# A change to a kernel

A Trainium2 kernel in raw Bass. Each change is traced through the code before it is run; then its result is given, and at the end why.

## The inputs

The reference program's inputs, by name, type and shape:

~~~text
L0_attn_x: float32 [4, 512, 128]
L0_attn_W_qkv: float32 [4, 128, 3072]
L0_attn_W_r: float32 [4, 128, 1024]
L0_attn_W_o: float32 [4, 1024, 128]
L0_attn_u: float32 [16, 64]
L0_attn_v: float32 [16, 64]
L0_attn_ln1_g: float32 [4, 128]
L0_attn_ln1_b: float32 [4, 128]
L0_attn_W_ff1: float32 [4, 128, 512]
L0_attn_b_ff1: float32 [4, 512]
L0_attn_W_ff2: float32 [4, 512, 128]
L0_attn_b_ff2: float32 [4, 128]
L0_attn_ln2_g: float32 [4, 128]
L0_attn_ln2_b: float32 [4, 128]
L0_ffn_gate_wi: float32 [128, 512]
L0_ffn_gate_bi: float32 [512]
L0_ffn_gate_wo: float32 [512, 128]
L0_ffn_gate_bo: float32 [128]
L0_ffn_exp_wi: float32 [8, 128, 512]
L0_ffn_exp_bi: float32 [8, 512]
L0_ffn_exp_wo: float32 [8, 512, 128]
L0_ffn_exp_bo: float32 [8, 128]
L0_c: float32 [4, 128]
L0_wmod: float32 [128, 768]
~~~

## The kernel

This version passes the check below. Parts that the changes do not touch are left out, as marked.

~~~python
from contextlib import ExitStack
import numpy as np
import concourse.bass as bass
from concourse import mybir
F32 = mybir.dt.float32
U32 = mybir.dt.uint32
ALU = mybir.AluOpType
ACT = mybir.ActivationFunctionType
AX_X = mybir.AxisListType.X
P = 128
EPS = 1e-5
SELU_SCALE = 1.0507009873554805
SELU_ALPHA = 1.6732632423543772
# ... lines 14 to 19 stand in the diff
    L, _, QKV = wqkv_d.shape
    HD = QKV // 3
    DH = 64
    PAIRS = HD // P
    DF = wf1_d.shape[2]
    FT = DF // P
    E = ewi_d.shape[0]
    KT = S // P
    NT = B * KT
# ... lines 29 to 38 stand in the diff
            return ctx.enter_context(nc.sbuf_tensor(name, shape, dt))
        def ps(name):
            return ctx.enter_context(nc.psum_tensor(name, [P, 512], F32))
# ... lines 42 to 49 stand in the diff
        CE = sb("CE", [P, B])
        CB = sb("CB", [P, B, P])
        WM = sb("WM", [P, 6 * D])
        WQKV = sb("WQKV", [P, QKV])
        WR = sb("WR", [P, HD])
        WO = sb("WO", [P, PAIRS, D])
        WF1 = sb("WF1", [P, DF])
        WF2 = sb("WF2", [P, FT, D])
        BF1 = sb("BF1", [P, FT])
        LN = sb("LN", [P, LNP, D])
        U = sb("U", [P, PAIRS])
        V_ = sb("V_", [P, PAIRS])
        RT = sb("RT", [P, S])
        ident = sb("ident", [P, P])
        Q = sb("Q", [P, 2, 2, S])
        K = sb("K", [P, 2 * PAIRS, S])
        VV = sb("VV", [P, 2, KT, P])
        PR = sb("PR", [P, 4, S])
        PT = sb("PT", [P, 2, 2, KT, S])
        VEC = sb("VEC", [P, PAIRS, S])
        F = sb("F", [P, FT, S])
        Y = sb("Y", [P, KT, D])
        Z = sb("Z", [P, KT, D])
        YT = sb("YT", [P, S])
# ... lines 74 to 80 stand in the diff
        ST = sb("ST", [P, NT, 6])
        MV = sb("MV", [P, NT, 2])
        VE = sb("VE", [P, NT])
        RS = sb("RS", [P, NT])
        HALF = sb("HALF", [P, NT])
# ... lines 86 to 88 left out
        EWO = VEC[:, :, :].rearrange("p a b -> p (a b)").rearrange("p (e f d) -> p e f d", e=E, f=FT)
        HID = PT[:, 0].rearrange("p a b c -> p (a b c)").rearrange("p (s f n) -> p s f n", s=2, f=FT)
        EX = PR
        RL = F
        ACC = Z
        TOP = sb("TOP", [P, KT, 8])
        TIX = sb("TIX", [P, KT, 8], U32)
        TIF = sb("TIF", [P, KT, 8])
        W12 = sb("W12", [P, KT, 2, E])
        WS = sb("WS", [P, KT, 2])
        WG = sb("WG", [P, KT, E])
        IOTA = sb("IOTA", [P, E])
        SB = [ps(f"SB{i}") for i in range(3)]
        TB = [ps(f"TB{i}") for i in range(2)]
        PVB = ps("PVB")
        PJ = [ps(f"PJ{i}") for i in range(2)]
        FB = [SB[0], SB[1], SB[2], PVB]
        ld_x, ld_c, ld_k, ld_moe, ld_ewo = (sem(n) for n in ("ld_x", "ld_c", "ld_k", "ld_moe", "ld_ewo"))
        ld_q = sem("ld_q")
        ld_o = sem("ld_o")
        ident_ok = sem("ident_ok")
        dve_ok = sem("dve_ok")
# ... lines 111 to 126 stand in the diff
            xt = x_d.rearrange("b (t p) d -> p (b t) d", p=P)
            ot = out_d.rearrange("b (t p) d -> p b t d", p=P)
            sp.dma_start(X[:, :].rearrange("p (t d) -> p t d", d=D), xt).then_inc(ld_x, 16)
            sp.dma_start(CT[:, :], c_d).then_inc(ld_c, 16)
            sp.dma_start(WM[:, :], wmod_d).then_inc(ld_c, 16)
            def load_q(l):
                sp.dma_start(WR[:, :], wr_d[l]).then_inc(ld_q, 16)
                sp.dma_start(WQKV[:, :], wqkv_d[l]).then_inc(ld_q, 16)
            def load_o(l):
                sp.dma_start(WO[:, :, :], wo_d[l].rearrange("(a p) d -> p a d", p=P)).then_inc(ld_o, 16)
                sp.dma_start(WF1[:, :], wf1_d[l]).then_inc(ld_o, 16)
                sp.dma_start(WF2[:, :, :], wf2_d[l].rearrange("(a p) d -> p a d", p=P)).then_inc(ld_o, 16)
                sp.dma_start(BF1[:, :], bf1_d[l]).then_inc(ld_o, 16)
                for n, row in enumerate((ln1g_d, ln1b_d, ln2g_d, ln2b_d)):
# ... lines 141 to 162 stand in the diff
                sp.wait_ge(fin_ok, g + 1)
                sp.dma_start(ot[:, g], X[:, g * S:(g + 1) * S].rearrange("p (t d) -> p t d", d=D)).then_inc(st_out, 16)
            sp.wait_ge(st_out, 16 * B)
        @block.gpsimd
        def _(pool):
            nc.gpsimd.memset(ident[:, :], 0.0).then_inc(ident_ok, 1)
            pool.wait_ge(ident_ok, 1)
            nc.gpsimd.affine_select(out=ident[:, :], in_=ident[:, :], compare_op=ALU.not_equal, fill=1.0, base=0,
                                    pattern=[[-1, P]], channel_multiplier=1).then_inc(ident_ok, 1)
            nc.gpsimd.iota(IOTA[:, :], [[1, E]], base=0, channel_multiplier=0,
# ... lines 173 to 175 left out
            def rstd(n, tiles):
                pool.wait_ge(var_ok, n)
                nc.gpsimd.tensor_tensor(RS[:, 0:tiles], VE[:, 0:tiles], HALF[:, 0:tiles], ALU.pow).then_inc(rstd_ok, 1)
            rstd(1, NT)
            with pool.Fori(0, L * B) as it:
                tiles = pool.snap(it * STEPS)
                for t in range(STEPS):
# ... lines 183 to 191 stand in the diff
                    wait_alone(pool, ee_ok, tiles + (j + 1))
                    e = EX[:, j % 4, :]
                    nc.gpsimd.tensor_scalar(e, e, 1.0, -1.0, ALU.min, ALU.add).then_inc(et_ok, 1)
        @block.scalar
        def _(act):
# ... lines 197 to 262 stand in the diff
                    u, f = divmod(j, FT)
                    bias = GBI[:, f:f + 1] if u == 0 else EBI[:, u - 1, f:f + 1]
                    act.wait_ge(e1_ok, tiles + (j + 1))
                    if j >= 4:
                        act.wait_ge(eh_ok, tiles + (j - 3))
                    nc.scalar.activation(EX[:, j % 4, :], FB[j % 4][:, :], ACT.Exp, bias=bias).then_inc(ee_ok, 1)
        @block.vector
        def _(dve):
            v = nc.vector
            def norm_stats(src, tiles, link, n):
                for t in range(tiles):
                    last = v.bn_stats(ST[:, t, :], src[:, t * D:(t + 1) * D])
                link(last)
                for t in range(tiles):
                    last = v.bn_aggr(MV[:, t, :], ST[:, t, :])
                link(last)
                v.tensor_scalar(VE[:, 0:tiles], MV[:, 0:tiles, 1], EPS, None, ALU.add).then_inc(var_ok, 1)
                wait_alone(dve, rstd_ok, n)
            def normalise(dst, src, tiles, link):
                for t in range(tiles):
                    last = v.tensor_scalar(dst[:, t * D:(t + 1) * D], src[:, t * D:(t + 1) * D], MV[:, t, 0:1],
                                           RS[:, t:t + 1], ALU.subtract, ALU.mult)
                link(last)
            def row(ap):
                return ap.unsqueeze(1).to_broadcast([P, KT, D])
            def tk(ap):
                return ap.rearrange("p (t d) -> p t d", d=D)
            def chain(base):
                n = [0]
                def link(ins):
                    n[0] += 1
                    ins.then_inc(dve_ok, 1)
                    if isinstance(base, int):
                        dve.wait_ge(dve_ok, base + n[0])
                    else:
                        wait_alone(dve, dve_ok, base + n[0])
                return link, n
            link, n0 = chain(0)
            dve.wait_ge(exp_c, 1)
            link(v.tensor_scalar(CE[:, :], CE[:, :], 1.0, None, ALU.add))
            link(v.reciprocal(CE[:, :], CE[:, :]))
            link(v.tensor_tensor(CE[:, :], CE[:, :], CT[:, :], ALU.mult))
            v.tensor_copy(CB[:, :, :], CE[:, :].unsqueeze(2).to_broadcast([P, B, P])).then_inc(cb_ok, 1)
            dve.wait_ge(ld_k, 48)
            v.tensor_scalar(U[:, :], U[:, :], QS, None, ALU.mult)
            v.tensor_scalar(V_[:, :], V_[:, :], QS, None, ALU.mult).then_inc(uv_ok, 1)
            def take_mod(n):
                for b in range(B):
                    dve.wait_ge(mod_ok, n * B + b + 1)
                    last = v.tensor_copy(MOD[:, b, :], PJ[b % 2][:, 0:3 * D])
                    last.then_inc(mod_in, 1)
                dve.wait_ge(mod_in, (n + 1) * B)
            def modulated(n, link):
                norm_stats(X, NT, link, n)
                normalise(H, X, NT, link)
                for b in range(B):
                    h = tk(H[:, b * S:(b + 1) * S])
                    last = v.scalar_tensor_tensor(out=h, in0=row(MOD[:, b, D:2 * D]), scalar=1.0, in1=h,
                                                  op0=ALU.add, op1=ALU.mult)
                link(last)
                for b in range(B):
                    h = tk(H[:, b * S:(b + 1) * S])
                    v.tensor_tensor(h, h, row(MOD[:, b, 0:D]), ALU.add).then_inc(norm_ok, 1)
            def take_transposed(n):
                for b in range(B):
                    dve.wait_ge(tr_ok, n * B + b + 1)
                    v.tensor_copy(HT[:, b * S:(b + 1) * S], TB[b % 2][:, :]).then_inc(tr_in, 1)
            def signed_gate(link):
                g = MOD[:, :, 2 * D:3 * D]
                a, s = tk(Y[:, :, :].rearrange("p a b -> p (a b)")), tk(Z[:, :, :].rearrange("p a b -> p (a b)"))
                link(v.scalar_tensor_tensor(out=a, in0=g, scalar=-1.0, in1=g, op0=ALU.mult, op1=ALU.max))
                link(v.tensor_scalar(a, a, 0.25, None, ALU.max))
                link(v.tensor_scalar(s, g, 0.0, 2.0, ALU.is_ge, ALU.mult))
                link(v.scalar_tensor_tensor(out=g, in0=s, scalar=-1.0, in1=a, op0=ALU.add, op1=ALU.mult))
            take_mod(0)
            dve.wait_ge(ld_x, 16)
# ... lines 339 to 355 stand in the diff
                    def take_pt(t):
                        p, r = divmod(t, TPP)
                        h, q = divmod(r, KT)
                        dve.wait_ge(pt_ok, tiles + (t + 1))
                        if p >= 2 and r == 0:
                            dve.wait_ge(pv_ok, it * PAIRS + (p - 1))
                        v.tensor_copy(PT[:, p % 2, h, :, q * P:(q + 1) * P],
                                      TB[t % 2][:, :].rearrange("p (t d) -> p t d", d=P)).then_inc(pt_in, 1)
                    for t in range(STEPS):
                        if t >= 1:
                            reciprocal(t - 1)
                        dve.wait_ge(score_ok, tiles + (t + 1))
                        v.tensor_reduce(NMX[:, t % 8:t % 8 + 1], SB[t % 3][:, :], AX_X, ALU.max, negate=True
# ... lines 369 to 412 stand in the diff
            GLINKS = 8 + UNITS - 1
            with dve.Fori(0, B) as g:
                tiles = dve.snap(g * TILES)
                links = dve.snap(g * GLINKS + before2)
                link, n3 = chain(links)
                def positive(j):
                    u, f = divmod(j, FT)
                    bias = GBI[:, f:f + 1] if u == 0 else EBI[:, u - 1, f:f + 1]
                    dve.wait_ge(ee_ok, tiles + (j + 1))
                    v.tensor_scalar(RL[:, j % 4, :], FB[j % 4][:, :], bias, 0.0, ALU.add, ALU.max).then_inc(er_ok, 1)
                def selu(j):
                    u, f = divmod(j, FT)
# ... lines 425 to 428 left out
                    v.scalar_tensor_tensor(out=HID[:, u % 2, f, :], in0=EX[:, j % 4, :], scalar=SELU_ALPHA,
                                           in1=RL[:, j % 4, :], op0=ALU.mult, op1=ALU.add).then_inc(eh_ok, 1)
                def top2():
                    for t in range(KT):
                        last = v.max(TOP[:, t, :], Y[:, t, :])
                    link(last)
                    for t in range(KT):
                        last = v.max_index(TIX[:, t, :], TOP[:, t, :], Y[:, t, :])
# ... lines 437 to 441 left out
                    for t in range(KT):
                        for k in range(2):
                            last = v.tensor_scalar(W12[:, t, k, :], IOTA[:, :], TIF[:, t, k:k + 1], TOP[:, t, k:k + 1],
# ... lines 445 to 447 left out
                def take_out(u):
                    dve.wait_ge(e2_ok, g * UNITS + (u + 1))
                    bias = GBO[:, :] if u == 0 else EBO[:, u - 1, :]
                    ins = v.scalar_tensor_tensor(out=y, in0=tk(PJ[u % 2][:, :]), scalar=SELU_SCALE, in1=row(bias),
                                                 op0=ALU.mult, op1=ALU.add)
                    ins.then_inc(ey_ok, 1)
# ... lines 454 to 457 left out
                    for t in range(KT):
# ... lines 459 to 461 left out
                        else:
                            last = v.scalar_tensor_tensor(out=ACC[:, t, :], in0=Y[:, t, :], scalar=w,
# ... lines 464 to 476 left out
                v.tensor_tensor(x, x, ACC[:, :, :].rearrange("p a b -> p (a b)"), ALU.add).then_inc(fin_ok, 1)
                assert n3[0] == GLINKS, n3
        @block.tensor
        def _(pe):
            mm = nc.tensor.matmul
            def mod_rows(n):
                for b in range(B):
# ... lines 484 to 486 left out
                    mm(PJ[b % 2][:, 0:3 * D], CB[:, b, :], WM[:, n * 3 * D:(n + 1) * 3 * D], start=True, stop=True
                       ).then_inc(mod_ok, 1)
            def transposes(bank, src, done):
                for t in range(KT):
                    last = nc.tensor.transpose(bank[:, t * P:(t + 1) * P], src[:, t * P:(t + 1) * P], ident[:, :])
                last.then_inc(done, 1)
            def transpose_all(n):
                for b in range(B):
                    pe.wait_ge(norm_ok, n * B + b + 1)
                    if b >= 2:
                        pe.wait_ge(tr_in, n * B + b - 1)
                    transposes(TB[b % 2], H[:, b * S:(b + 1) * S], tr_ok)
            pe.wait_ge(cb_ok, 1)
            pe.wait_ge(ld_c, 32)
# ... lines 501 to 538 stand in the diff
                           ).then_inc(score_ok, 1)
                    def turn(t):
                        pe.wait_ge(prob_ok, tiles + (t + 1))
                        if t >= 2:
                            pe.wait_ge(pt_in, tiles + (t - 1))
# ... lines 544 to 600 stand in the diff
                def hidden(u):
                    for f in range(FT):
                        j = u * FT + f
                        if j >= 4:
                            pe.wait_ge(er_ok, tiles + (j - 3))
                        w = GWI[:, f * P:(f + 1) * P] if u == 0 else EWI[:, u - 1, f * P:(f + 1) * P]
                        mm(FB[j % 4][:, :], w, HT[:, bass.ts(g, S)], start=True, stop=True).then_inc(e1_ok, 1)
                def second(u):
                    pe.wait_ge(eh_ok, tiles + (u + 1) * FT)
                    if u >= 2:
                        pe.wait_ge(ey_ok, g * UNITS + (u - 1))
                    for q in range(KT):
                        for f in range(FT):
                            w = GWO[:, f, :] if u == 0 else EWO[:, u - 1, f, :]
                            last = mm(PJ[u % 2][:, q * P:(q + 1) * P], HID[:, u % 2, f, q * P:(q + 1) * P], w,
                                      start=(f == 0), stop=(f == FT - 1))
                    last.then_inc(e2_ok, 1)
# ... lines 618 to 623 left out
def kernel(**inputs):
# ... lines 625 to 627 left out
    B, S, D = a["L0_attn_x"].shape
    L = a["L0_attn_W_qkv"].shape[0]
    FT = a["L0_attn_b_ff1"].shape[1] // P
    E = a["L0_ffn_exp_bi"].shape[0]
# ... lines 632 to 655 left out
~~~

## The check

Each version is built for the chip and then run in the instruction-level simulator with its race detector on. The run must end, and the outputs must be finite and agree with the reference within bounds. A version can fail by a data race, a semaphore race, a deadlock, NaN or inf, wrong values, a read of memory that it has not written, or a refusal by the build. The simulator fills memory that was never written with NaN and refuses most reads of bytes that still belong to an earlier tile. The race detector takes semaphore waits and drains, with what follows from them, as order. Queue order serves between TensorE's matmuls and transposes, except in the row-tile case below; on another engine it does not order a compute instruction's write after an earlier compute instruction's read, whatever the distance. It also counts as data races, when nothing orders them, two engines on one PSUM bank and 32-partition quadrant, reads included; two matmuls from different row tiles of one tiling mode into one bank and quadrant; and two Pool instructions in which different Q7 cores both read or both write the same 16 partitions, the cores being counted from each operand's start partition. A wait on an engine's compute instruction covers its earlier compute instructions. Most reads of SBUF or PSUM bytes last written under another tensor's name are refused, padding included.

## Change 1, to the kernel above

~~~diff
--- before.py
+++ after.py
@@ -14,6 +14,13 @@
 def wait_alone(engine, signal, value):
     engine.wait_ge(signal, value)
     engine.nop(nofuse=True)
+def places(fills, first_bank):
+    on, found = [0, 0], {}
+    for n, key in enumerate(fills):
+        bank = (n + first_bank) % 2
+        on[bank] += 1
+        found[key] = (n + 1, bank, on[bank])
+    return found, on
 def adaln_block(nc, x_d, wqkv_d, wr_d, wo_d, u_d, v_d, ln1g_d, ln1b_d, wf1_d, bf1_d, wf2_d, bf2_d, ln2g_d, ln2b_d,
                 gwi_d, gbi_d, gwo_d, gbo_d, ewi_d, ebi_d, ewo_d, ebo_d, c_d, wmod_d, rt_d, out_d):
     B, S, D = x_d.shape
@@ -29,10 +36,23 @@
     STEPS = PAIRS * 2 * KT
     QS = DH ** -0.5
     TPP = 2 * KT
-    FILLS = 3 * PAIRS
+    LAST = PAIRS - 1
+    fill_at = {("o", 0): 4, ("h1", 0): 13, ("f2", 0): 23, ("h2", 0): 32}
+    fill_at |= {("f1", f): t for f, t in enumerate((15, 16, 18, 20))}
+    for p in range(PAIRS):
+        fill_at |= {("q", p + 1): p * TPP + 1, ("k", p + 1): p * TPP + 3, ("v", p + 1): p * TPP + 6}
+    fill_at["v", PAIRS] = STEPS
+    at_step = {t: key for key, t in fill_at.items()}
+    Y_AT, Z_AT, HTC_AT, H1_AT, H2_AT = 6, 25, LAST * TPP - 1, 13, 32
+    PROLOGUE, PRO_ON = places([("kr", p) for p in range(PAIRS)] + [("q", 0), ("k", 0), ("v", 0)], 0)
+    BODY, BODY_ON = places(sorted(fill_at, key=fill_at.get), len(PROLOGUE) % 2)
+    END, END_ON = places([("o", 0), ("h1", 0)] + [("f1", f) for f in range(FT)] + [("f2", 0), ("h2", 0)], 0)
+    LAYER_FILLS = len(PROLOGUE) + B * len(BODY)
+    LAYER_ON = [PRO_ON[k] + B * BODY_ON[k] for k in range(2)]
+    assert len(at_step) == len(fill_at) and (L * B) & (L * B - 1) == 0 and B & (B - 1) == 0
     UNITS = E + 1
     LNP = 5
-    LOADS_Q, LOADS_O = 2, 8
+    LOADS_Q, LOADS_O = 2, 9
     ctx = ExitStack()
     with ctx:
         def sb(name, shape, dt=F32):
@@ -42,8 +62,8 @@
         def sem(name):
             return ctx.enter_context(nc.semaphore(name))
         X = sb("X", [P, NT * D])
-        H = sb("H", [P, NT * D])
-        HT = sb("HT", [P, B * S])
+        H = sb("H", [P, (B + 1) * KT * D])
+        HT = sb("HT", [P, (B + 1) * S])
         HTC = sb("HTC", [P, S])
         MOD = sb("MOD", [P, B, 3 * D])
         CT = sb("CT", [P, B])
@@ -74,7 +94,7 @@
         GWI = sb("GWI", [P, DF])
         GWO = sb("GWO", [P, FT, D])
         GBI = sb("GBI", [P, FT])
-        EWI = sb("EWI", [P, E, DF])
+        EWI = K[:, :, :].rearrange("p a b -> p (a b)")[:, 0:E * DF].rearrange("p (e f) -> p e f", e=E)
         EBI = sb("EBI", [P, E, FT])
         GBO = sb("GBO", [P, D])
         EBO = sb("EBO", [P, E, D])
@@ -111,16 +131,22 @@
         var_ok, rstd_ok = sem("var_ok"), sem("rstd_ok")
         exp_c, cb_ok, mod_ok, mod_in = sem("exp_c"), sem("cb_ok"), sem("mod_ok"), sem("mod_in")
         norm_ok, tr_ok, tr_in = sem("norm_ok"), sem("tr_ok"), sem("tr_in")
-        kr_ok, kr_in = sem("kr_ok"), sem("kr_in")
         uv_ok, htc_ok = sem("uv_ok"), sem("htc_ok")
-        proj_ok, proj_in = sem("proj_ok"), sem("proj_in")
+        fill_ok = sem("fill_ok")
+        bank_in = [sem(f"bank{i}_in") for i in range(2)]
         score_ok, max_ok, exp_ok, rec_ok, prob_ok = (sem(n) for n in ("score_ok", "max_ok", "exp_ok", "rec_ok", "prob_ok"))
         pt_ok, pt_in, pv_ok, vec_in = sem("pt_ok"), sem("pt_in"), sem("pv_ok"), sem("vec_in")
-        wo_ok, h1_ok, h1t_ok, h1t_in, ff1_ok, relu_a, relu_d, ff2_ok, h2_ok, h2t_ok, h2t_in = (
-            sem(n) for n in ("wo_ok", "h1_ok", "h1t_ok", "h1t_in", "ff1_ok", "relu_a", "relu_d", "ff2_ok", "h2_ok",
-                             "h2t_ok", "h2t_in"))
+        h1_ok, h2_ok = sem("h1_ok"), sem("h2_ok")
         e1_ok, ee_ok, er_ok, et_ok, eh_ok, e2_ok, ey_ok, fin_ok, st_out = (
             sem(n) for n in ("e1_ok", "ee_ok", "er_ok", "et_ok", "eh_ok", "e2_ok", "ey_ok", "fin_ok", "st_out"))
+        def fills_before(l, b):
+            return l * LAYER_FILLS + b * len(BODY) + len(PROLOGUE)
+        def on_bank_before(k, l, b):
+            return l * LAYER_ON[k] + b * BODY_ON[k] + (PRO_ON[k] + 1)
+        def first_item(it):
+            return (L * B - it) >> ((L * B).bit_length() - 1)
+        def item_before(it):
+            return ((it + (B - 1)) & (B - 1)) + first_item(it)
         block = ctx.enter_context(nc.Block())
         @block.sync
         def _(sp):
@@ -141,22 +167,23 @@
                     sp.dma_start(LN[:, n, :], row[l].partition_broadcast(P)).then_inc(ld_o, 16)
                 sp.dma_start(LN[:, 4, :], bf2_d[l].partition_broadcast(P)).then_inc(ld_o, 16)
             load_q(0)
-            sp.dma_start(RT[:, :], rt_d).then_inc(ld_k, 16)
+            sp.dma_start(RT[:, :], rt_d).then_inc(ld_o, 16)
             sp.dma_start(U[:, :], u_d).then_inc(ld_k, 16)
             sp.dma_start(V_[:, :], v_d).then_inc(ld_k, 16)
             load_o(0)
             for dst, src in ((GWI[:, :], gwi_d), (GWO[:, :, :], gwo_d.rearrange("(a p) d -> p a d", p=P)),
-                             (GBI[:, :], gbi_d), (EWI[:, :, :], ewi_d.rearrange("e p f -> p e f")),
+                             (GBI[:, :], gbi_d),
                              (EBI[:, :, :], ebi_d), (GBO[:, :], gbo_d.partition_broadcast(P)),
                              (EBO[:, :, :], ebo_d.rearrange("e d -> (e d)").partition_broadcast(P).rearrange("p (e d) -> p e d", e=E))):
                 sp.dma_start(dst, src).then_inc(ld_moe, 16)
             with sp.Fori(1, L) as l:
-                wait_alone(sp, kr_ok, l * PAIRS)
-                wait_alone(sp, proj_ok, l * (B * FILLS))
+                wait_alone(sp, fill_ok, (l - 1) * LAYER_FILLS + (LAYER_FILLS - len(BODY) + BODY["v", PAIRS][0]))
                 load_q(l)
-                wait_alone(sp, h2t_in, l * B)
+                _, k, n = BODY["h2", 0]
+                wait_alone(sp, bank_in[k], on_bank_before(k, l, 0) + n)
                 load_o(l)
-            sp.wait_ge(wo_ok, L * B)
+            sp.wait_ge(fill_ok, L * LAYER_FILLS + END["o", 0][0])
+            sp.dma_start(EWI, ewi_d.rearrange("e p f -> p e f")).then_inc(ld_ewo, 16)
             for e in range(E):
                 sp.dma_start(EWO[:, e], ewo_d[e].rearrange("(a p) d -> p a d", p=P)).then_inc(ld_ewo, 16)
             for g in range(B):
@@ -183,9 +210,13 @@
                     wait_alone(pool, rec_ok, tiles + (t + 1))
                     pr = PR[:, t % 4, :]
                     nc.gpsimd.tensor_scalar(pr, pr, RC[:, t % 8:t % 8 + 1], 1.0, ALU.mult, ALU.mult).then_inc(prob_ok, 1)
-                rstd(it * 2 + 2, KT)
-                rstd(it * 2 + 3, KT)
-            rstd(2 * L * B + 2, NT)
+                    if t == Y_AT + 1:
+                        rstd(it * 2 + 2, KT)
+                    if t == Z_AT + 1:
+                        rstd(it * 2 + 3, KT)
+            rstd(2 * L * B + 2, KT)
+            rstd(2 * L * B + 3, KT)
+            rstd(2 * L * B + 4, NT)
             with pool.Fori(0, B) as g:
                 tiles = pool.snap(g * (UNITS * FT))
                 for j in range(UNITS * FT):
@@ -197,66 +228,71 @@
             act.wait_ge(ld_c, 32)
             nc.scalar.activation(CE[:, :], CT[:, :], ACT.Exp, scale=-1.0).then_inc(exp_c, 1)
             act.wait_ge(uv_ok, 1)
+            def take_q(p, bank):
+                for h in range(2):
+                    src = bank[h * DH:(h + 1) * DH, :]
+                    for r, bias in enumerate((U, V_)):
+                        c = p % PAIRS
+                        last = nc.scalar.activation(Q[r * DH:(r + 1) * DH, p % 2, h, :], src, ACT.Identity, scale=QS,
+                                                    bias=bias[h * DH:(h + 1) * DH, c:c + 1])
+                return last
+            def take_k(p, bank, row):
+                c = p % PAIRS
+                nc.scalar.copy(K[row:row + DH, 2 * c, :], bank[0:DH, :])
+                return nc.scalar.copy(K[row:row + DH, 2 * c + 1, :], bank[DH:P, :])
+            def take_v(p, bank):
+                return nc.scalar.copy(VV[:, p % 2], bank[:, :].rearrange("p (t d) -> p t d", d=P))
+            def take_fill(key, table, fills, slot):
+                kind, p = key
+                n, k, _ = table[key]
+                bank = PJ[k]
+                act.wait_ge(fill_ok, fills + n)
+                if kind == "q":
+                    take_q(p, bank).then_inc(bank_in[k], 1)
+                elif kind == "k":
+                    take_k(p, bank, 0).then_inc(bank_in[k], 1)
+                elif kind == "kr":
+                    take_k(p, bank, DH).then_inc(bank_in[k], 1)
+                elif kind == "v":
+                    take_v(p, bank).then_inc(bank_in[k], 1)
+                elif kind == "h1":
+                    nc.scalar.copy(YT[:, :], bank[:, :]).then_inc(bank_in[k], 1)
+                elif kind == "f1":
+                    nc.scalar.activation(F[:, p, :], bank[:, :], ACT.Relu, bias=BF1[:, p:p + 1]).then_inc(bank_in[k], 1)
+                elif kind == "h2":
+                    nc.scalar.copy(HT[:, bass.ts(slot, S)], bank[:, :]).then_inc(bank_in[k], 1)
+            def on_act(key):
+                return key[0] in ("q", "k", "kr", "v", "h1", "h2") or key[0] == "f1" and key[1] % 2 == 0
             with act.Fori(0, L) as l:
-                for p in range(PAIRS):
-                    act.wait_ge(kr_ok, l * PAIRS + (p + 1))
-                    bank = PJ[p % 2]
-                    nc.scalar.copy(K[DH:P, 2 * p, :], bank[0:DH, :])
-                    nc.scalar.copy(K[DH:P, 2 * p + 1, :], bank[DH:P, :]).then_inc(kr_in, 1)
+                start = act.snap(l * LAYER_FILLS)
+                for key in PROLOGUE:
+                    take_fill(key, PROLOGUE, start, 0)
                 with act.Fori(0, B) as b:
                     it = act.snap(l * B + b)
+                    slot = act.snap(item_before(it))
                     tiles = act.snap(it * STEPS)
-                    fills = act.snap(it * FILLS)
-                    def take_q(p):
-                        act.wait_ge(proj_ok, fills + (3 * p + 1))
-                        bank = PJ[(3 * p) % 2]
-                        for h in range(2):
-                            src = bank[h * DH:(h + 1) * DH, :]
-                            for r, bias in enumerate((U, V_)):
-                                last = nc.scalar.activation(Q[r * DH:(r + 1) * DH, p % 2, h, :], src, ACT.Identity, scale=QS,
-                                                            bias=bias[h * DH:(h + 1) * DH, p:p + 1])
-                        last.then_inc(proj_in, 1)
-                    def take_k(p):
-                        act.wait_ge(proj_ok, fills + (3 * p + 2))
-                        bank = PJ[(3 * p + 1) % 2]
-                        nc.scalar.copy(K[0:DH, 2 * p, :], bank[0:DH, :])
-                        nc.scalar.copy(K[0:DH, 2 * p + 1, :], bank[DH:P, :]).then_inc(proj_in, 1)
-                    def take_v(p):
-                        act.wait_ge(proj_ok, fills + (3 * p + 3))
-                        nc.scalar.copy(VV[:, p % 2], PJ[(3 * p + 2) % 2][:, :].rearrange("p (t d) -> p t d", d=P)
-                                       ).then_inc(proj_in, 1)
+                    fills = act.snap(fills_before(l, b))
                     def take_vec(p):
                         act.wait_ge(pv_ok, it * PAIRS + (p + 1))
                         nc.scalar.copy(VEC[:, p, :], PVB[:, :]).then_inc(vec_in, 1)
-                    take_q(0)
-                    take_k(0)
-                    take_v(0)
                     for t in range(STEPS):
                         act.wait_ge(max_ok, tiles + (t + 1))
                         if t >= 4:
                             act.wait_ge(pt_ok, tiles + (t - 3))
                         nc.scalar.activation(PR[:, t % 4, :], SB[t % 3][:, :], ACT.Exp, bias=NMX[:, t % 8:t % 8 + 1],
                                              accum_out=SUM[:, t % 8:t % 8 + 1]).then_inc(exp_ok, 1)
+                        if t in at_step and on_act(at_step[t]):
+                            take_fill(at_step[t], BODY, fills, slot)
                         p, r = divmod(t, TPP)
-                        if p + 1 < PAIRS:
-                            if r == 1:
-                                take_q(p + 1)
-                            if r == 3:
-                                take_k(p + 1)
-                            if r == 6:
-                                take_v(p + 1)
-                        if r == 6 and p >= 1:
+                        if r == 6 and 1 <= p < LAST:
                             take_vec(p - 1)
-                    take_vec(PAIRS - 1)
-                    act.wait_ge(h1t_ok, it + 1)
-                    nc.scalar.copy(YT[:, :], TB[0][:, :]).then_inc(h1t_in, 1)
-                    act.wait_ge(ld_o, (l + 1) * (16 * 9))
-                    for f in range(0, FT, 2):
-                        act.wait_ge(ff1_ok, it * FT + (f + 1))
-                        nc.scalar.activation(F[:, f, :], FB[f][:, :], ACT.Relu, bias=BF1[:, f:f + 1]).then_inc(relu_a, 1)
-                    act.wait_ge(h2t_ok, it + 1)
-                    nc.scalar.copy(HT[:, bass.ts(b, S)], TB[1][:, :]).then_inc(h2t_in, 1)
-            act.wait_ge(ld_moe, 16 * 7)
+                    take_vec(LAST - 1)
+                    take_fill(("v", PAIRS), BODY, fills, slot)
+                    take_vec(LAST)
+            for key in END:
+                if on_act(key):
+                    take_fill(key, END, L * LAYER_FILLS, B - 1)
+            act.wait_ge(ld_moe, 16 * 6)
             with act.Fori(0, B) as g:
                 tiles = act.snap(g * (UNITS * FT))
                 for j in range(UNITS * FT):
@@ -339,17 +375,67 @@
             modulated(1, link)
             take_transposed(0)
             dve.wait_ge(tr_in, B)
+            v.tensor_copy(HTC[:, :], HT[:, 0:S])
+            v.memset(H[:, B * S:(B + 1) * S], 0.0)
+            v.memset(VEC[:, :, :].rearrange("p a b -> p (a b)"), 0.0).then_inc(htc_ok, 1)
+            dve.wait_ge(htc_ok, 1)
+            dve.sem_inc(bank_in[0], 1)
+            dve.sem_inc(bank_in[1], 1)
+            dve.sem_inc(vec_in, 1)
             signed_gate(link)
             before = n0[0]
-            LINKS = 11
+            LINKS = 9
+            y, z = Y[:, :, :].rearrange("p a b -> p (a b)"), Z[:, :, :].rearrange("p a b -> p (a b)")
+            def finish(n, it, slot, link, table, fills):
+                def bank_of(key):
+                    m, k, _ = table[key]
+                    dve.wait_ge(fill_ok, fills + m)
+                    return PJ[k], bank_in[k]
+                if n == 0:
+                    bank, free = bank_of(("o", 0))
+                    v.tensor_tensor(y, bank[:, :], H[:, bass.ts(slot, S)], ALU.add).then_inc(free, 1)
+                    wait_alone(dve, free, bank_total(table, ("o", 0)))
+                elif n in (1, 7):
+                    for t in range(KT):
+                        last = v.bn_stats(ST[:, t, :], (y, z)[n == 7][:, t * D:(t + 1) * D])
+                    link(last)
+                elif n in (2, 8):
+                    for t in range(KT):
+                        last = v.bn_aggr(MV[:, t, :], ST[:, t, :])
+                    link(last)
+                    v.tensor_scalar(VE[:, 0:KT], MV[:, 0:KT, 1], EPS, None, ALU.add).then_inc(var_ok, 1)
+                elif n in (3, 9):
+                    wait_alone(dve, rstd_ok, it * 2 + (2 if n == 3 else 3))
+                    normalise(*((y, y) if n == 3 else (z, z)), KT, link)
+                elif n == 4:
+                    link(v.tensor_tensor(tk(y), tk(y), row(LN[:, 0, :]), ALU.mult))
+                elif n == 5:
+                    v.tensor_tensor(tk(y), tk(y), row(LN[:, 1, :]), ALU.add).then_inc(h1_ok, 1)
+                elif n == 6:
+                    bank, free = bank_of(("f2", 0))
+                    v.tensor_tensor(tk(z), tk(bank[:, :]), row(LN[:, 4, :]), ALU.add).then_inc(free, 1)
+                    wait_alone(dve, free, bank_total(table, ("f2", 0)))
+                elif n == 10:
+                    link(v.tensor_tensor(tk(z), tk(z), row(LN[:, 2, :]), ALU.mult))
+                elif n == 11:
+                    v.tensor_tensor(tk(z), tk(z), row(LN[:, 3, :]), ALU.add).then_inc(h2_ok, 1)
+                elif n == 12:
+                    wait_alone(dve, h2_ok, it + 1)
+                    link(v.tensor_copy(H[:, bass.ts(slot, S)], z))
+            def take_relu(f, table, fills):
+                m, k, _ = table["f1", f]
+                dve.wait_ge(fill_ok, fills + m)
+                v.tensor_scalar(F[:, f, :], PJ[k][:, :], BF1[:, f:f + 1], 0.0, ALU.add, ALU.max).then_inc(bank_in[k], 1)
             with dve.Fori(0, L) as l:
                 with dve.Fori(0, B) as b:
                     it = dve.snap(l * B + b)
+                    slot = dve.snap(item_before(it))
                     tiles = dve.snap(it * STEPS)
+                    fills = dve.snap(fills_before(l, b))
                     links = dve.snap(it * LINKS + before)
                     link, n1 = chain(links)
-                    wait_alone(dve, h2t_in, it)
-                    v.tensor_copy(HTC[:, :], HT[:, bass.ts(b, S)]).then_inc(htc_ok, 1)
+                    def bank_total(table, key):
+                        return on_bank_before(table[key][1], l, b) + table[key][2]
                     def reciprocal(t):
                         dve.wait_ge(exp_ok, tiles + (t + 1))
                         v.reciprocal(RC[:, t % 8:t % 8 + 1], SUM[:, t % 8:t % 8 + 1]).then_inc(rec_ok, 1)
@@ -369,44 +455,45 @@
                                         ).then_inc(max_ok, 1)
                         if t >= 2:
                             take_pt(t - 2)
+                        if Y_AT <= t < Y_AT + 6:
+                            finish(t - Y_AT, it, slot, link, BODY, fills)
+                        if Z_AT <= t < Z_AT + 7:
+                            finish(6 + t - Z_AT, it, slot, link, BODY, fills)
+                        if t in at_step and at_step[t][0] == "f1" and at_step[t][1] % 2:
+                            take_relu(at_step[t][1], BODY, fills)
+                        if t == HTC_AT:
+                            dve.wait_ge(fill_ok, fills + BODY["v", LAST][0])
+                            _, k, _ = BODY["h2", 0]
+                            wait_alone(dve, bank_in[k], bank_total(BODY, ("h2", 0)))
+                            v.tensor_copy(HTC[:, :], HT[:, bass.ts((b + 1) & (B - 1), S)]).then_inc(htc_ok, 1)
                     reciprocal(STEPS - 1)
                     take_pt(STEPS - 2)
                     take_pt(STEPS - 1)
-                    y, z = Y[:, :, :].rearrange("p a b -> p (a b)"), Z[:, :, :].rearrange("p a b -> p (a b)")
-                    dve.wait_ge(wo_ok, it + 1)
-                    link(v.tensor_tensor(y, PJ[0][:, :], H[:, bass.ts(b, S)], ALU.add))
-                    norm_stats(y, KT, link, it * 2 + 2)
-                    normalise(y, y, KT, link)
-                    dve.wait_ge(ld_o, (l + 1) * (16 * 9))
-                    link(v.tensor_tensor(tk(y), tk(y), row(LN[:, 0, :]), ALU.mult))
-                    v.tensor_tensor(tk(y), tk(y), row(LN[:, 1, :]), ALU.add).then_inc(h1_ok, 1)
-                    for f in range(1, FT, 2):
-                        dve.wait_ge(ff1_ok, it * FT + (f + 1))
-                        v.tensor_scalar(F[:, f, :], FB[f][:, :], BF1[:, f:f + 1], 0.0, ALU.add, ALU.max
-                                        ).then_inc(relu_d, 1)
-                    dve.wait_ge(ff2_ok, it + 1)
-                    link(v.tensor_tensor(tk(z), tk(PJ[1][:, :]), row(LN[:, 4, :]), ALU.add))
-                    norm_stats(z, KT, link, it * 2 + 3)
-                    normalise(z, z, KT, link)
-                    link(v.tensor_tensor(tk(z), tk(z), row(LN[:, 2, :]), ALU.mult))
-                    link(v.tensor_tensor(tk(z), tk(z), row(LN[:, 3, :]), ALU.add))
-                    v.tensor_copy(H[:, bass.ts(b, S)], z).then_inc(h2_ok, 1)
                     assert n1[0] == LINKS, n1
-            dve.wait_ge(h2t_in, L * B)
-            link, n2 = chain(L * B * LINKS + before)
+            link, n1 = chain(L * B * LINKS + before)
+            def bank_total(table, key):
+                return L * LAYER_ON[table[key][1]] + table[key][2] + 1
+            for n in range(6):
+                finish(n, L * B, B - 1, link, END, L * LAYER_FILLS)
+            for f in range(1, FT, 2):
+                take_relu(f, END, L * LAYER_FILLS)
+            for n in range(6, 13):
+                finish(n, L * B, B - 1, link, END, L * LAYER_FILLS)
+            link, n2 = chain((L * B + 1) * LINKS + before)
             def add_branch(x, branch, b):
                 link(v.tensor_tensor(branch, branch, row(MOD[:, b, 2 * D:3 * D]), ALU.mult))
                 return v.tensor_tensor(x, x, branch, ALU.add)
+            dve.wait_ge(dve_ok, (L * B + 1) * LINKS + before)
             for b in range(B):
                 last = add_branch(tk(X[:, b * S:(b + 1) * S]), tk(H[:, b * S:(b + 1) * S]), b)
             link(last)
             take_mod(1)
-            modulated(2 * L * B + 2, link)
+            modulated(2 * L * B + 4, link)
             take_transposed(1)
             dve.wait_ge(tr_in, 2 * B)
             signed_gate(link)
-            before2 = L * B * LINKS + before + n2[0]
-            dve.wait_ge(ld_moe, 16 * 7)
+            before2 = (L * B + 1) * LINKS + before + n2[0]
+            dve.wait_ge(ld_moe, 16 * 6)
             dve.wait_ge(ident_ok, 4)
             TILES = UNITS * FT
             y, acc = Y[:, :, :], ACC[:, :, :]
@@ -501,38 +588,72 @@
             mod_rows(0)
             pe.wait_ge(ident_ok, 4)
             transpose_all(0)
-            pe.wait_ge(ld_k, 48)
-            pe.wait_ge(tr_in, B)
+            pe.wait_ge(htc_ok, 1)
+            pe.wait_ge(ld_o, 16)
+            def part(key, table, fills, on_bank, params, done_pairs, first=True, last=True):
+                kind, p = key
+                n, k, m = table[key]
+                bank = PJ[k]
+                if first:
+                    pe.wait_ge(bank_in[k], on_bank[k] + (m - 1))
+                if kind in ("q", "k"):
+                    c = (0 if kind == "q" else HD) + p % PAIRS * P
+                    ins = mm(bank[:, :], WQKV[:, c:c + P], HTC[:, :], start=True, stop=True)
+                elif kind == "v":
+                    c = 2 * HD + p % PAIRS * P
+                    for i in range(KT):
+                        ins = mm(bank[:, i * P:(i + 1) * P], HTC[:, i * P:(i + 1) * P], WQKV[:, c:c + P],
+                                 start=True, stop=True)
+                elif kind == "kr":
+                    ins = mm(bank[:, :], WR[:, p * P:(p + 1) * P], RT[:, :], start=True, stop=True)
+                elif kind in ("o", "f2"):
+                    if kind == "o" and first:
+                        pe.wait_ge(ld_o, params)
+                        pe.wait_ge(vec_in, done_pairs + 1)
+                    if kind == "f2" and first:
+                        for f in range(FT):
+                            _, j, i = table["f1", f]
+                            pe.wait_ge(bank_in[j], on_bank[j] + i)
+                    src, w, tiles_k = (VEC, WO, PAIRS) if kind == "o" else (F, WF2, FT)
+                    for q in range(0 if first else KT // 2, KT if last else KT // 2):
+                        for i in range(tiles_k):
+                            ins = mm(bank[:, q * P:(q + 1) * P], src[:, i, q * P:(q + 1) * P], w[:, i, :],
+                                     start=(i == 0), stop=(i == tiles_k - 1))
+                    if not last:
+                        return
+                elif kind in ("h1", "h2"):
+                    src = (Y if kind == "h1" else Z)[:, :, :].rearrange("p a b -> p (a b)")
+                    for i in range(KT):
+                        ins = nc.tensor.transpose(bank[:, i * P:(i + 1) * P], src[:, i * P:(i + 1) * P], ident[:, :])
+                elif kind == "f1":
+                    if p == 0:
+                        _, j, i = table["h1", 0]
+                        pe.wait_ge(bank_in[j], on_bank[j] + i)
+                    ins = mm(bank[:, :], WF1[:, p * P:(p + 1) * P], YT[:, :], start=True, stop=True)
+                ins.then_inc(fill_ok, 1)
             with pe.Fori(0, L) as l:
-                pe.wait_ge(ld_q, (l + 1) * (16 * LOADS_Q))
-                for p in range(PAIRS):
-                    if p >= 2:
-                        pe.wait_ge(kr_in, l * PAIRS + (p - 1))
-                    mm(PJ[p % 2][:, :], WR[:, p * P:(p + 1) * P], RT[:, :], start=True, stop=True).then_inc(kr_ok, 1)
-                wait_alone(pe, kr_in, (l + 1) * PAIRS)
+                fills = pe.snap(l * LAYER_FILLS)
+                on_bank = [pe.snap(l * LAYER_ON[k] + 1) for k in range(2)]
+                wait_alone(pe, ld_q, (l + 1) * (16 * LOADS_Q))
+                for key in PROLOGUE:
+                    part(key, PROLOGUE, fills, on_bank, 0, 0)
                 with pe.Fori(0, B) as b:
                     it = pe.snap(l * B + b)
                     tiles = pe.snap(it * STEPS)
-                    fills = pe.snap(it * FILLS)
+                    fills = pe.snap(fills_before(l, b))
+                    on_bank = [pe.snap(on_bank_before(k, l, b)) for k in range(2)]
                     pairs = pe.snap(it * PAIRS)
-                    pe.wait_ge(htc_ok, it + 1)
-                    def fill(p, part):
-                        n = 3 * p + part
-                        if n >= 2:
-                            pe.wait_ge(proj_in, fills + (n - 1))
-                        bank = PJ[n % 2]
-                        w = WQKV[:, part * HD + p * P:part * HD + (p + 1) * P]
-                        if part < 2:
-                            last = mm(bank[:, :], w, HTC[:, :], start=True, stop=True)
-                        else:
-                            for k in range(KT):
-                                last = mm(bank[:, k * P:(k + 1) * P], HTC[:, k * P:(k + 1) * P], w, start=True, stop=True)
-                        last.then_inc(proj_ok, 1)
+                    params = pe.snap((((it + (B - 1)) >> (B.bit_length() - 1)) + first_item(it)) * (16 * LOADS_O) + 16)
                     def score(t):
                         p, r = divmod(t, TPP)
                         h, q = divmod(r, KT)
-                        if r == 0:
-                            pe.wait_ge(proj_in, fills + (3 * p + 2))
+                        if t == 0:
+                            for k in range(2):
+                                pe.wait_ge(bank_in[k], on_bank[k])
+                        elif r == 0:
+                            for kind in ("q", "k"):
+                                _, j, i = BODY[kind, p]
+                                pe.wait_ge(bank_in[j], on_bank[j] + i)
                         if t >= 3:
                             pe.wait_ge(exp_ok, tiles + (t - 2))
                         mm(SB[t % 3][:, :], Q[:, p % 2, h, q * P:(q + 1) * P], K[:, 2 * p + h, :], start=True, stop=True
@@ -544,57 +665,57 @@
                         transposes(TB[t % 2], PR[:, t % 4, :], pt_ok)
                     def values(p, k):
                         if k == 0:
-                            pe.wait_ge(proj_in, fills + (3 * p + 3))
+                            if p >= 1:
+                                _, j, i = BODY["v", p]
+                                pe.wait_ge(bank_in[j], on_bank[j] + i)
+                                pe.wait_ge(vec_in, pairs + (p + 1))
                             pe.wait_ge(pt_in, tiles + (p + 1) * TPP)
-                            if p >= 1:
-                                pe.wait_ge(vec_in, pairs + p)
                         for h in range(2):
                             last = mm(PVB[h * DH:(h + 1) * DH, :], VV[:, p % 2, k, h * DH:(h + 1) * DH],
                                       PT[:, p % 2, h, k, :], start=(k == 0), stop=(k == KT - 1))
                         if k == KT - 1:
                             last.then_inc(pv_ok, 1)
-                    for part in range(3):
-                        fill(0, part)
                     for t in range(STEPS):
                         p, r = divmod(t, TPP)
                         score(t)
                         if t >= 2:
                             turn(t - 2)
-                        if p + 1 < PAIRS and r in (1, 3, 6):
-                            fill(p + 1, {1: 0, 3: 1, 6: 2}[r])
-                        if p >= 1 and 2 <= r < 2 + KT:
+                        if t in at_step:
+                            key = at_step[t]
+                            if key == ("h1", 0):
+                                pe.wait_ge(h1_ok, it + 1)
+                            if key == ("h2", 0):
+                                pe.wait_ge(h2_ok, it + 1)
+                            if key == ("q", PAIRS):
+                                pe.wait_ge(htc_ok, it + 2)
+                            part(key, BODY, fills, on_bank, params, pairs, last=key[0] not in ("o", "f2"))
+                        elif t - 1 in at_step and at_step[t - 1][0] in ("o", "f2"):
+                            part(at_step[t - 1], BODY, fills, on_bank, params, pairs, first=False)
+                        if 1 <= p < LAST and 2 <= r < 2 + KT:
                             values(p - 1, r - 2)
+                        if p == LAST and r >= TPP - 2:
+                            values(p - 1, r - (TPP - 2))
+                    values(LAST - 1, KT - 2)
                     turn(STEPS - 2)
+                    values(LAST - 1, KT - 1)
+                    part(("v", PAIRS), BODY, fills, on_bank, params, pairs)
                     turn(STEPS - 1)
                     for k in range(KT):
-                        values(PAIRS - 1, k)
-                    pe.wait_ge(vec_in, pairs + PAIRS)
-                    pe.wait_ge(ld_o, (l + 1) * (16 * 9))
-                    for q in range(KT):
-                        for p in range(PAIRS):
-                            last = mm(PJ[0][:, q * P:(q + 1) * P], VEC[:, p, q * P:(q + 1) * P], WO[:, p, :],
-                                      start=(p == 0), stop=(p == PAIRS - 1))
-                    last.then_inc(wo_ok, 1)
-                    pe.wait_ge(h1_ok, it + 1)
-                    transposes(TB[0], Y[:, :, :].rearrange("p a b -> p (a b)"), h1t_ok)
-                    pe.wait_ge(h1t_in, it + 1)
-                    for f in range(FT):
-                        mm(FB[f][:, :], WF1[:, f * P:(f + 1) * P], YT[:, :], start=True, stop=True).then_inc(ff1_ok, 1)
-                    pe.wait_ge(relu_a, (it + 1) * (FT // 2))
-                    pe.wait_ge(relu_d, (it + 1) * (FT // 2))
-                    for q in range(KT):
-                        for f in range(FT):
-                            last = mm(PJ[1][:, q * P:(q + 1) * P], F[:, f, q * P:(q + 1) * P], WF2[:, f, :],
-                                      start=(f == 0), stop=(f == FT - 1))
-                    last.then_inc(ff2_ok, 1)
-                    pe.wait_ge(h2_ok, it + 1)
-                    transposes(TB[1], Z[:, :, :].rearrange("p a b -> p (a b)"), h2t_ok)
-            pe.wait_ge(h2t_in, L * B)
+                        values(LAST, k)
+            on_bank = [L * LAYER_ON[k] + 1 for k in range(2)]
+            for key in END:
+                if key == ("h1", 0):
+                    pe.wait_ge(h1_ok, L * B + 1)
+                if key == ("h2", 0):
+                    pe.wait_ge(h2_ok, L * B + 1)
+                part(key, END, L * LAYER_FILLS, on_bank, L * 16 * LOADS_O + 16, L * B * PAIRS)
+            for k in range(2):
+                pe.wait_ge(bank_in[k], L * LAYER_ON[k] + 1 + END_ON[k])
             mod_rows(1)
             transpose_all(1)
             pe.wait_ge(tr_in, 2 * B)
-            pe.wait_ge(ld_moe, 16 * 7)
-            pe.wait_ge(ld_ewo, 16 * E)
+            pe.wait_ge(ld_moe, 16 * 6)
+            pe.wait_ge(ld_ewo, 16 * (E + 1))
             TILES = UNITS * FT
             with pe.Fori(0, B) as g:
                 tiles = pe.snap(g * TILES)
~~~

### Trace

1. Hunks in order.
- 14: adds `places`, a table giving each fill its ordinal, bank and count on that bank.
- 29: `FILLS` goes; `fill_at`, `PROLOGUE`, `BODY`, `END`, `LAYER_ON` come; `LOADS_O` becomes 9.
- 42: H and HT gain a slot B.
- 74: EWI becomes a view of K.
- 111: `kr_*`, `proj_*`, `wo_ok`, `relu_*` and others give way to `fill_ok` and two `bank_in`; register helpers added.
- 141: RT's DMA increments `ld_o` instead of `ld_k`; EWI's load moves to `ld_ewo`; SP's waits change.
- 183: the Pool rstd calls move into the step loop, plus two at the end.
- 197: ScalarE drains fills by table; `ld_moe` threshold 16*6.
- 339, 369: VectorE zeroes H slot B and VEC, increments `bank_in` and `vec_in`, and finishes the previous item in slices (`finish`).
- 501, 544: TensorE issues fills by `part`, waits `htc_ok` then `ld_o` 16, and waits `16 * (E + 1)` on `ld_ewo`.

2. Schedule table. The transposes show KT = 4 and TPP = 8. `("h2", 0): 32` needs STEPS above 32; take PAIRS = 6 as a trial, so STEPS = 48. Sorted BODY steps: q1 1, k1 3, o 4, v1 6, q2 9, k2 11, h1 13, v2 14, f1 at 15, 16, 18, 20 with q3 17 and k3 19 between, v3 22, f2 23, q4 25, k4 27, v4 30, h2 32, q5 33, k5 35, v5 38, q6 41, k6 43, v6 48. That is 26 fills. PROLOGUE has 9, so PRO_ON = [5, 4], the body starts on bank 1, and BODY_ON = [13, 13]. Steps 5 and 24 hold no fill, so the second halves of o and f2 are issued by the `elif`.

3. Is the bank arithmetic aligned? VectorE gives each `bank_in` 1 through `dve.sem_inc`. The first PROLOGUE fill on bank 0 waits `on_bank[0] + 0` = 1; the second waits 2, after one drain. The first body fill, q1 on bank 1, is its fifth there; `on_bank_before(1, 0, 0)` = 0 + 0 + 5, and `m - 1` = 0, so it waits 5 = 1 + 4 drains. Item 1 adds 13. These agree.

4. Which slot does the delayed finish use? With B = 2 and L*B a power of two, `first_item(0)` = 1 and `item_before(0)` = 1 + 1 = 2, the zeroed slot. At it = 1 it is (2 & 1) + 0 = 0; at it = 2 it is 1. Next input: in item 1 the HTC copy takes HT[0] after h2 of item 1, which carries item 0's result. Correct for layer 1. The last item copies once more, and its extra q, k, v are not used.

5. Parameter waits. `params` at it = 0 is (0 + 1) * 144 + 16 = 160: nine load_o DMAs plus RT. At it = 1 it is (2 >> 1) * 144 + 16 = 160; at it = 2, 3 >> 1 = 1 gives 160 again, right for finishing layer 0's last item; at it = 3 it is 304. This arithmetic is built around RT counting on `ld_o`.

6. That raises the question of what is left on `ld_k`. Before the change three DMAs raised it: RT, U and V_, for 48. After it the lines are `sp.dma_start(RT[:, :], rt_d).then_inc(ld_o, 16)`, `sp.dma_start(U[:, :], u_d).then_inc(ld_k, 16)` and `sp.dma_start(V_[:, :], v_d).then_inc(ld_k, 16)`. The total is 32. The diff removes TensorE's `pe.wait_ge(ld_k, 48)`, but there is a second waiter, on VectorE, in the printed prologue: `dve.wait_ge(ld_k, 48)`, just before `v.tensor_scalar(U[:, :], U[:, :], QS, ...)`. It lies between lines 264 and 338, and the hunks around it start at 197 (ending at 262) and at 339. No hunk touches it.

7. Could something else bring `ld_k` to 48? The SP block is printed whole from its first DMA to `st_out`, with the diff's hunk in its middle; the Fori repeats only `load_q` and `load_o`, which use `ld_q` and `ld_o`. Lines 173 to 175 in the Pool block are left out, but the old code had exactly 48 from its three printed DMAs for a wait of 48, and no printed line there names `ld_k`. Nothing in the new VectorE code adds to it either; its `sem_inc` calls go to the banks and `vec_in`, and stand later anyway. The value stops at 32.

8. Follow the stop. VectorE passes `exp_c`, its three links and `cb_ok`, then waits for 48 for ever. `uv_ok` is never raised, so ScalarE stops at `act.wait_ge(uv_ok, 1)`. VectorE never reaches `take_mod(0)` or `modulated(1, link)`, so `norm_ok` and `var_ok` stay 0; TensorE stops in `mod_rows(0)` or at the latest in `transpose_all(0)`, and Pool stops in `rstd(1, NT)`. SP waits on `fill_ok`. Every engine is blocked.

9. The other new wait: `pe.wait_ge(ld_o, 16)` is meant for RT, while ten DMAs on `ld_o` can be in flight together. The Trainium skill's page "DMA: Bandwidth & Descriptors" says that two DMAs in flight sharing one semaphore can fill each other's count, and that DMAs through one engine are not ordered. Taken alone, such a wait could be met by WO's or WF1's increments while RT is partly unlanded. But this wait follows `pe.wait_ge(htc_ok, 1)`, and `htc_ok` comes from VectorE after its stopped wait, so TensorE does not execute it.

10. Remaining places, briefly. `ld_moe` now has GWI, GWO, GBI, EBI, GBO, EBO = 6 DMAs for 96, matching all three 16*6 waits. `ld_ewo` has 1 + E, matching. EWI in K is loaded after `fill_ok` reaches `L * LAYER_FILLS + END["o", 0][0]`; TensorE issued all scores before that fill, and K's last drains are waited through the bank counts. LINKS: n = 1, 2, 3, 4 link once each, 7, 8, 9, 10, 12 once each, total 9, as asserted. None of this feeds `ld_k`.

11. Weighing. The stop at `dve.wait_ge(ld_k, 48)` with only 32 available is certain on every schedule and comes in the prologue. The `ld_o` wait at 16 lies behind that stop; a report on it could come first only if the detector judged waits that never execute. The forecast is a hang with VectorE on `ld_k`.

Verdict before the run: it deadlocks (chance of passing: 2 in 100).

### Result

The version deadlocked.

~~~text
DeadlockException: Deadlock detected!
simulate(): machine quiescent with 20 timeline(s) still parked — deadlock:
  The program has branches, so an instruction said to be still to come may never run.
  Core 0: DVE is stuck at I-1496 (TensorScalarPtr, kernel.py:343): ld_k (Sem102) is 32 and must be >= 48. Everything found on this core that adds to it has run; SP I-59 (DMACopy, kernel.py:172) is the last in program order.
  Core 0: ACT
~~~

## Trying a fix

Steps 6 to 8 found it: VectorE needs `ld_k` 48, but U and V_ supply 32, since RT raises `ld_o`. Returning RT to `ld_k` restores 48 and replaces step 9's `ld_o` 16; both 16 offsets must then go.

~~~diff
--- before.py
+++ after.py
@@ -168,5 +168,5 @@
                 sp.dma_start(LN[:, 4, :], bf2_d[l].partition_broadcast(P)).then_inc(ld_o, 16)
             load_q(0)
-            sp.dma_start(RT[:, :], rt_d).then_inc(ld_o, 16)
+            sp.dma_start(RT[:, :], rt_d).then_inc(ld_k, 16)
             sp.dma_start(U[:, :], u_d).then_inc(ld_k, 16)
             sp.dma_start(V_[:, :], v_d).then_inc(ld_k, 16)
@@ -590,5 +590,5 @@
             transpose_all(0)
             pe.wait_ge(htc_ok, 1)
-            pe.wait_ge(ld_o, 16)
+            pe.wait_ge(ld_k, 48)
             def part(key, table, fills, on_bank, params, done_pairs, first=True, last=True):
                 kind, p = key
@@ -644,5 +644,5 @@
                     on_bank = [pe.snap(on_bank_before(k, l, b)) for k in range(2)]
                     pairs = pe.snap(it * PAIRS)
-                    params = pe.snap((((it + (B - 1)) >> (B.bit_length() - 1)) + first_item(it)) * (16 * LOADS_O) + 16)
+                    params = pe.snap((((it + (B - 1)) >> (B.bit_length() - 1)) + first_item(it)) * (16 * LOADS_O))
                     def score(t):
                         p, r = divmod(t, TPP)
@@ -709,5 +709,5 @@
                 if key == ("h2", 0):
                     pe.wait_ge(h2_ok, L * B + 1)
-                part(key, END, L * LAYER_FILLS, on_bank, L * 16 * LOADS_O + 16, L * B * PAIRS)
+                part(key, END, L * LAYER_FILLS, on_bank, L * 16 * LOADS_O, L * B * PAIRS)
             for k in range(2):
                 pe.wait_ge(bank_in[k], L * LAYER_ON[k] + 1 + END_ON[k])
~~~

Three DMAs bring `ld_k` to exactly 48, so VectorE proceeds and TensorE reads RT only after it has landed. Each layer adds 9 * 16 = 144 to `ld_o`, and `params` and END ask for whole multiples of 144, so no wait exceeds its supply. The new risk is a mistake in that offset arithmetic; a second risk is a race in the reordered attention loop, which the deadlock hid. The bank and slot counts agree when recounted, so passing is likely. Chance of passing: 84 in 100.

The patched version ran through, but was refused by a rule of the check.

~~~text
negative_wait: it waits on a semaphore against a negative constant, or a register that may be negative, for which a chip waits for ever: leave such a wait out: ['PE_tmp_3098']
loaded_wait: it waits on a semaphore against a value that is loaded from memory and that nothing bounds; a chip waits for ever on a negative one: load it with value_load(min_val=, max_val=), which asserts them, or wait against max(value, 0): ['PE_tmp_3098']
~~~

### A second try, on top of the first

The first fault is gone: the version ran through, and a refusal that the deadlock hid now shows. Both rules name one TensorE register, `PE_tmp_3098`, held possibly negative or unbounded; no line is given. Likely it is `params`, from the change: the only printed TensorE wait value built with a subtraction, `L * B - it` in `first_item`, and shifts. Recounted for L = B = 2 it is 144, 144, 144, 288, never negative, but likely not provable by the check. A repair can order each layer's parameters with plain products. TensorE can wait for 144 before the loop, and at each item's end for `(l + 1) * 144`: `load_o(l)` follows the first item's h2 drain, so that wait can end. Then `l * 144` suffices at o.

~~~diff
--- before.py
+++ after.py
@@ -591,4 +591,5 @@
             pe.wait_ge(htc_ok, 1)
             pe.wait_ge(ld_k, 48)
+            pe.wait_ge(ld_o, 16 * LOADS_O)
             def part(key, table, fills, on_bank, params, done_pairs, first=True, last=True):
                 kind, p = key
@@ -644,5 +645,5 @@
                     on_bank = [pe.snap(on_bank_before(k, l, b)) for k in range(2)]
                     pairs = pe.snap(it * PAIRS)
-                    params = pe.snap((((it + (B - 1)) >> (B.bit_length() - 1)) + first_item(it)) * (16 * LOADS_O))
+                    params = pe.snap(l * (16 * LOADS_O))
                     def score(t):
                         p, r = divmod(t, TPP)
@@ -703,4 +704,5 @@
                     for k in range(KT):
                         values(LAST, k)
+                    pe.wait_ge(ld_o, (l + 1) * (16 * LOADS_O))
             on_bank = [L * LAYER_ON[k] + 1 for k in range(2)]
             for key in END:
~~~

All `ld_o` thresholds on TensorE become constants or products of a loop index, none below 0. The wait before the loop covers item 0; the one at each item's end covers the next item's o fill, and `fill_ok` carries that order to ScalarE and VectorE. SP needs nothing from TensorE past h2 to issue `load_o(l)`, so no cycle arises. The remaining risk is that the named register belongs to another wait. Chance of passing: 83 in 100.

The patched version passed the check.

The patched version passed; it was not run on a chip. The RT hunks cure the missing count. Replacing `params` removed the refusal, which bears out that reading. But with `it` from 0 to `L * B - 1` the old value is never negative, so there the second patch only satisfies the check and cures no fault that a chip would meet. The wait at each item's end adds more order than needed: it holds TensorE before the next item's early scores, though the parameters are first needed at its o fill. The wait before the loop likewise holds the first layer's prologue fills until all nine parameter DMAs have landed. RT's move to `ld_o` is given up. No run tested a hunk alone.

## Why change 1 failed

The deciding rule comes from the code and the message: a wait above the sum of all increments never ends. Before the change RT's increment completed that sum for the same VectorE line. A chip would hang too (not run), since the Trainium skill's page on debugging hangs lists an unsatisfiable semaphore wait as a cause.

The second rule comes from the refusal: a wait's register must be provably not negative, since a chip waits for ever on a negative one. The kernel's earlier TensorE waits on `ld_o` used `(l + 1) * (16 * 9)`, which is plainly positive. The change replaced it with a value built by a subtraction and shifts.

The trace in hindsight. The forecast was right. Step 6 decided it by counting 32 on `ld_k` against the untouched VectorE wait.

Step 7 leaned in part on left-out Pool lines; the message settles that doubt, since nothing further adds to `ld_k`.

Step 9's `pe.wait_ge(ld_o, 16)`, with ten DMAs able to share `ld_o`, lay behind the stop, so the failed run did not reach it. In the patched version TensorE waits for the full 48 on `ld_k` instead.

Step 5 recounted the values of `params` rightly but did not ask whether the check could bound them. That refusal showed only once the deadlock was gone.

Steps 2 to 5 used trial values for PAIRS and B. The verdict does not depend on them.

To carry over. When a change moves a DMA's increment to another semaphore, add up what is left on the old one and compare it with every engine's wait on it, including waits that no hunk shows. Then look at each new computed wait value: it must be provably not negative, as well as right.
